# A change to a kernel

A Trainium2 kernel in raw Bass. Each change is traced through the code before it is run; then its result is given, and at the end why.

## The inputs

From the reference program:

~~~python
kernel_name = 'mk_xattn_ffn_d1_seqx_r4_22b2cf'
~~~

The reference program's inputs, by name, type and shape:

~~~text
x: float32 [16, 256, 256]
ctx_1024: float32 [16, 120, 256]
L0_xattn_Wq: float32 [256, 256]
L0_xattn_bq: float32 [256]
L0_xattn_Wk: float32 [256, 256]
L0_xattn_bk: float32 [256]
L0_xattn_Wv: float32 [256, 256]
L0_xattn_bv: float32 [256]
L0_ffn_Wr: float32 [8, 256]
L0_ffn_br: float32 [8]
L0_ffn_W1: float32 [8, 1024, 256]
L0_ffn_b1: float32 [8, 1024]
L0_ffn_W2: float32 [8, 256, 1024]
L0_ffn_b2: float32 [8, 256]
L0_ffn_ln_w: float32 [256]
L0_ffn_ln_b: float32 [256]
~~~

## The kernel

This version passes the check below. Parts that the changes do not touch are left out, as marked.

~~~python
from contextlib import ExitStack
import concourse.bass as bass
from concourse import mybir
F32 = mybir.dt.float32
F16 = mybir.dt.float16
BF16 = mybir.dt.bfloat16
I32 = mybir.dt.int32
U32 = mybir.dt.uint32
ALU = mybir.AluOpType
ACT = mybir.ActivationFunctionType
AX = mybir.AxisListType
P = 128
EPS_LN = 1e-5
EPS_FFN = 1e-12
W_SCALE = 64.0
def at_least(eng, sem, n):
    if not (isinstance(n, int) and n <= 0):
        eng.wait_ge(sem, n)
def alone(eng, sem, n, tally):
    if not (isinstance(n, int) and n <= 0):
        eng.wait_ge(sem, n)
        eng.sem_inc(tally, 1)
def build(nc, x, ctx_in, Wq, bq, Wk, bk, Wv, bv, Wr, br, W1, b1, W2, b2, ln_w, ln_b, out):
    NB, SQ, D = x.shape
    SK = ctx_in.shape[1]
    E, FF, _ = W1.shape
    KD = D // P
    KF = FF // P
    TJ = SQ // P
    NT = NB * TJ
    TOK = NB * SQ
    TOPK = 2
    TB = 2
    BT = TB * P
    FULL = TOPK * TOK // BT
    SHORT = E - 1
    BLOCKS = FULL + SHORT
    HALF = FULL // 2
    PER_EXPERT = TOK // P
    UNITS = E * PER_EXPERT + E * TB
    QUAD = 2
    SCALE = float(D) ** -0.5
    assert KD == 2 and TJ == 2 and NB == 2 * E and FULL % 4 == 0 and SHORT % 2 == 1 and SK <= P
    FIELDS = 3
    slot_table = nc.dram_tensor("slot_table", (UNITS * P, FIELDS), I32).ap()
    tokens_dram = nc.dram_tensor("tokens_dram", (TOK, D), F32).ap()
    z_rows = nc.dram_tensor("z_rows", (TOK + UNITS * P, D), F32).ap()
# ... lines 48 to 55 left out
    with ExitStack() as stack:
        def sb(name, shape, dt=F32):
            return stack.enter_context(nc.sbuf_tensor(name, shape, dt))
        def sem(name):
            return stack.enter_context(nc.semaphore(name))
        def sem2(name):
            return [sem(f"{name}{i}") for i in range(2)]
        WE = KF * D
# ... lines 64 to 68 left out
        ident = sb("ident", [P, P])
        ones = sb("ones", [P, P])
        before = sb("before", [P, P], BF16)
# ... lines 72 to 77 left out
        wvt = sb("wvt", [P, KD, D])
# ... lines 79 to 96 left out
        PADS = -(-UNITS // P)
        pad_home = [late_hi[:, 1024:], late_hi[:, 1024 + FIELDS * P:], late_lo[:, 3 * KD * D:]]
        pad_rows = [pad_home[i][:, 0:FIELDS * P].bitcast(I32).rearrange("p (q c) -> p q c", c=FIELDS) for i in range(PADS)]
        ctx_sb = [sb(f"ctx_sb{i}", [P, D]) for i in range(2)]
# ... lines 101 to 105 left out
        xn = [sb(f"xn{i}", [P, TJ, D]) for i in range(2)]
        xn2 = [sb(f"xn2_{i}", [P, TJ, D]) for i in range(2)]
        xnt = sb("xnt", [P, KD, SQ])
        work = sb("work", [P, KD * SQ + 2 * KD * SK + 2 * D + 2 * SK + TJ * SK + TJ * P + 64])
        cut = [0]
        def piece(rows, cols):
            cut[0] += cols
            return work[0:rows, cut[0] - cols:cut[0]]
        xn2t = piece(P, KD * SQ).rearrange("p (k q) -> p k q", k=KD)
        ctxt = piece(P, KD * SK).rearrange("p (k s) -> p k s", k=KD)
# ... lines 116 to 120 left out
        rinv = sb("rinv", [P, TJ])
# ... lines 122 to 162 left out
        def by_batch(t):
            return t[:, :].bitcast(F32).rearrange("p (b j d) -> p b j d", b=NB, j=TJ)
# ... lines 165 to 173 left out
        bank = [stack.enter_context(nc.psum_tensor(f"bank{i}", [P, 512], F32)) for i in range(8)]
        b_x = bank[0][:, :].rearrange("p (k q) -> p k q", k=KD)
        b_ctxt = bank[1][:, 0:KD * SK].rearrange("p (k s) -> p k s", k=KD)
        b_kt = bank[1][:, 256:256 + KD * SK].rearrange("p (k s) -> p k s", k=KD)
        b_v = bank[2][0:SK, 0:D]
        b_s = bank[3][:, 0:TJ * SK].rearrange("p (j s) -> p j s", j=TJ)
        b_pt = bank[3][0:SK, 256:512].rearrange("p (j q) -> p j q", j=TJ)
        b_o = bank[4][:, :].rearrange("p (j d) -> p j d", j=TJ)
        b_lg = bank[5][:, 0:TJ * E].rearrange("p (j e) -> p j e", j=TJ)
        b_rank = bank[5][:, 64:64 + TJ * E].rearrange("p (j e) -> p j e", j=TJ)
        b_w = [bank[6][:, :], bank[7][:, :]]
        f_h = bank[0:4]
        f_x = bank[4][:, :].rearrange("p (k q) -> p k q", k=KD)
        f_y = [bank[5 + t][:, 0:D] for t in range(TB)]
        HB = len(f_h)
        def tiles(m):
            return 1 if isinstance(m, int) and m >= HALF else TB
        def landed(m):
            return 16 * (TB * HALF + m - HALF) if isinstance(m, int) and m > HALF else 16 * TB * m
# ... lines 193 to 205 left out
        ctx_loaded = sem2("ctx_loaded")
        w_loaded = sem2("w_loaded")
        dve_self = sem("dve_self")
        xn_ready = sem("xn_ready")
        stats_ready = sem("stats_ready")
        rn_ready = sem("rn_ready")
        xn2_ready = sem("xn2_ready")
        xn2_stored = sem2("xn2_stored")
        ctxt_mm = sem("ctxt_mm")
        ctxt_ready = sem("ctxt_ready")
        k_mm = sem("k_mm")
        kt_ready = sem("kt_ready")
        v_mm = sem("v_mm")
        v_ready = sem("v_ready")
        xt_mm = sem("xt_mm")
        xnt_ready = sem("xnt_ready")
# ... lines 222 to 226 left out
        o_mm = sem("o_mm")
        x1_ready = sem("x1_ready")
        x2t_mm = sem("x2t_mm")
        xn2t_ready = sem("xn2t_ready")
        lg_mm = sem("lg_mm")
# ... lines 232 to 275 left out
        max_self = sem("max_self")
# ... lines 277 to 279 left out
        N_SMALL = 6
        PEEL = 8
        GROUPS = 3
        LATE = 4
        SLOTS = (1, 3)
        ROUTED = 64
# ... lines 286 to 298 left out
        def late_groups(do, first, end):
            for n in range(first, end):
                do(NB + 5 + n // 4, None, n % 4)
        def steps(eng, step, last):
            def one(m, u):
                back = []
                for d in range(6):
                    t = 2 * m + u
                    inside = not isinstance(t, int) or 0 <= t - d < NB
                    back.append((m - (d + 1 - u) // 2, (u + d) % 2) if inside else None)
                step(2 * m + u, u, *back)
            for t in range(PEEL):
                one(t // 2, t % 2)
            with eng.Fori(PEEL // 2, NB // 2) as m:
                one(m, 0)
                one(m, 1)
            for t in range(NB, NB + last):
                one(t // 2, t % 2)
        @block.sync
        def _(sp):
            def load_rows_in(m, p):
                b = 2 * m + p
                at_least(sp, x_loaded[p], 16 * m)
                sp.dma_start(x1[:, bass.ds(b, 1), :, :].rearrange("p a j d -> p (a j) d"), x_v[:, bass.ds(b, 1), :, :].rearrange("p a j d -> p (a j) d")).then_inc(x_loaded[p], 16)
                at_least(sp, ctxt_mm, b - 1)
                sp.dma_start(ctx_sb[p][0:SK, :], ctx_v[:, bass.ds(b, 1), :].rearrange("p a d -> p (a d)")).then_inc(ctx_loaded[p], 16)
            def load_weights(m, p):
                b = 2 * m + p
                at_least(sp, w_mm, GROUPS * (b - 1))
                if p:
                    dst = stage[1][:, :].rearrange("p (k f) -> p k f", k=KD)[:, :, 0:GROUPS * 2 * P]
                    src = w2_v[:, bass.ds(m, 1), :, 0:GROUPS * 2 * P]
                else:
                    dst = stage[0][:, 0:GROUPS * 2 * D].rearrange("p (c d) -> p c d", d=D)
                    src = w1_v[:, bass.ds(m, 1), 0:GROUPS * 2, :]
                sp.dma_start(dst, src.rearrange("p a c d -> p (a c) d")).then_inc(w_loaded[p], 16)
            def load_late(r):
                sp.wait_ge(w_mm, GROUPS * (NB - 1) if r == 0 else GROUPS * NB + 4 * (r - 1))
                e = slice(4 * (r % 2), 4 * (r % 2) + 4)
                if r < 2:
                    dst = stage[r % 2][:, :].rearrange("p (e c d) -> p e c d", e=4, d=D)
                    src = w1_v[:, e, GROUPS * 2:, :]
                else:
                    dst = stage[r % 2][:, :].rearrange("p (e k f) -> p e k f", e=4, k=KD)
                    src = w2_v[:, e, :, GROUPS * 2 * P:]
                for a in range(4):
                    ins = sp.dma_start(dst[:, a], src[:, a]).then_inc(w_loaded[r % 2], 16)
# ... lines 346 to 361 left out
            load_weights(0, 1)
            def step(t, u, measure, project, attend, renorm, route, publish):
                ahead = measure is not None and not (isinstance(t, int) and t < 2)
                if ahead:
                    load_rows_in(*measure)
                if isinstance(t, int) and t in (NB, NB + 1, NB + 3):
                    load_late((NB, NB + 1, NB + 3).index(t))
                if route is not None:
                    mr, pr = route
                    r = 2 * mr + pr
                    sp.wait_ge(xn2_ready, r + 1)
                    sp.dma_start(tok_v[:, bass.ds(r, 1), :, :].rearrange("p a j d -> p (a j) d"), xn2[pr][:, :, :]).then_inc(xn2_stored[pr], 16)
                    sp.dma_start(z_v[:, bass.ds(r, 1), :, :].rearrange("p a j d -> p (a j) d"), xn2[pr][:, :, :]).then_inc(xn2_stored[pr], 16)
                if ahead:
                    load_weights(*measure)
            steps(sp, step, 4)
            load_late(3)
            sp.wait_ge(ctxt_mm, NB)
            sp.dma_start(lnb_bc[:, :], ln_b.partition_broadcast(P)).then_inc(shift_loaded, 16)
            for p in range(2):
                sp.wait_ge(published[p], ROUTED * NB // 2)
            sp.wait_ge(blocks_ready, 1)
            def load_rows(m, p):
                j = 2 * m + p
                at_least(sp, idx_loaded[p], 16 * m)
                tb = tiles(m)
                r = sp.value_load(row[0:1, bass.ds(j, 1)], min_val=0, max_val=UNITS - tb)
                sp.dma_start(idx_all[:, bass.ds(j, 1), 0:tb, :].rearrange("p a j c -> p (a j c)"),
                             slot_table[bass.ds(r * P, tb * P), :].rearrange("(p j) c -> p (j c)", j=tb)).then_inc(idx_loaded[p], 16)
# ... lines 391 to 417 left out
        def _(pool):
# ... lines 419 to 441 left out
            def then_self(ins):
                tick[0] += 1
                ins.then_inc(pool_self, 1)
                pool.wait_ge(pool_self, tick[0])
            def norm(count, mean, var, nmu, ve, half, scale, shift, eps, ready):
                nc.gpsimd.tensor_scalar(nmu, mean, -1.0, None, ALU.mult)
                nc.gpsimd.tensor_scalar(ve, var, eps, None, ALU.add).then_inc(norm_self, 1)
                pool.wait_ge(norm_self, 2 * count + 1)
                nc.gpsimd.tensor_tensor(scale, ve, half, ALU.pow).then_inc(norm_self, 1)
                pool.wait_ge(norm_self, 2 * count + 2)
                nc.gpsimd.tensor_tensor(shift, nmu, scale, ALU.mult).then_inc(ready, 1)
            def step(t, u, measure, project, attend, renorm, route, publish):
                if measure is not None or renorm is not None:
                    w = slice(0 if measure is not None else 1, 2 if renorm is not None else 1)
                    at_least(pool, xn_ready, min(t - 1, NB) if isinstance(t, int) else t - 1)
                    at_least(pool, xn2_ready, t - 4)
                    alone(pool, stats_ready, t + 1, tally_pool)
                    norm(t, mv[u][:, w, :, 0], mv[u][:, w, :, 1], nmu[u][:, w, :], ve[u][:, w, :], minus_half[:, w, :],
                         rn[u][:, w, 0, :], rn[u][:, w, 1, :], EPS_LN, rn_ready)
                if publish is not None:
                    m, p = publish
                    b = 2 * m + p
                    n = TJ * TOPK
                    if isinstance(b, int) and b == 0:
                        pool.wait_ge(table_blank, 16 * PADS)
                    at_least(pool, published[p], ROUTED * m)
                    nc.gpsimd.tensor_copy(rows_now[p][:, :, 0:2], ids[:, bass.ds(b * n, n), :]).then_inc(rows_copied, 1)
                    pool.wait_ge(rows_copied, b + 1)
                    alone(pool, leads_ready, b + 1, tally_pool)
                    alone(pool, slots_ready, b + 1, tally_pool)
                    for a in range(n):
                        nc.gpsimd.indirect_dma_start(
                            out=slot_table, out_offset=bass.IndirectOffsetOnAxis(ap=slots[p][:, a:a + 1], axis=0),
                            in_=rows_now[p][:, a, :], in_offset=None).then_inc(published[p], 16)
# ... lines 476 to 491 left out
            def give(m, p):
# ... lines 493 to 502 left out
                for t in range(tb):
                    nc.gpsimd.indirect_dma_start(
                        out=z_rows, out_offset=bass.IndirectOffsetOnAxis(ap=sidx[p][:, t:t + 1], axis=0),
                        in_=y_sb[p][:, t, :], in_offset=None, compute_op=ALU.add).then_inc(scattered[p], 16)
            pool.wait_ge(blocks_ready, 1)
            pool.wait_ge(setup_ev, 5)
# ... lines 509 to 533 left out
            def root(q):
                s = slice(QUAD * q, QUAD * (q + 1))
                pool.wait_ge(ve3_ready, q + 1)
                nc.gpsimd.tensor_tensor(rs3[:, s, :], ve3[:, s, :], half3, ALU.pow).then_inc(rs3_ready, 1)
            def add_rows(b):
                pool.wait_ge(zw_ready, b + 1)
                nc.gpsimd.tensor_tensor(o_all[:, b, :, :], zw_all[:, b, :, :], x1[:, b, :, :], ALU.add).then_inc(o_ready, 1)
            root(0)
            root(1)
# ... lines 543 to 549 left out
        def _(pe):
# ... lines 551 to 563 left out
            for c in range(KD):
                nc.tensor.transpose(bank[4][:, c * E:(c + 1) * E], wr_in[:, c * P:(c + 1) * P], ident[0:E, 0:E])
            nc.tensor.transpose(bank[4][:, 64:64 + E * KF], b1_in, ident[0:E * KF, 0:E * KF]).then_inc(setup_mm, 1)
            pe.wait_ge(bq_spread, 1)
            for c in range(KD):
# ... lines 569 to 580 left out
            def transpose_group(t, project, i):
                if group_of(t, project, i) is None:
                    return
                n, w, p, second_w, e, g, starts = group_of(t, project, i)
                if starts:
                    pe.wait_ge(w_loaded[p], 16 * (e + 1) if project is not None else 16 * (E + 4 * (second_w + 1)))
                at_least(pe, wlo_ready, n - 1)
                for q in range(4):
                    c, k = q // 2, q % 2
                    if project is not None:
                        c += 2 * g
                        col = k * FF + c * P if second_w else c * D + k * P
                    else:
                        col = (e % 4) * 4 * P + (k * 2 * P + c * P if second_w else c * D + k * P)
                    ins = nc.tensor.transpose(b_w[w][:, q * P:(q + 1) * P], stage[p][:, col:col + P], ident[:, :])
                ins.then_inc(w_mm, 1)
            def turned(out, src, count):
                for k in range(KD):
                    for j in range(TJ):
                        ins = nc.tensor.transpose(out[:, k, j * P:(j + 1) * P], src[:, j, k * P:(k + 1) * P], ident[:, :])
                ins.then_inc(count, 1)
            def step(t, u, measure, project, attend, renorm, route, publish):
                if attend is not None:
                    ma, pa = attend
                    a = 2 * ma + pa
                    pe.wait_ge(xnt_ready, a + 1)
                    pe.wait_ge(kt_ready, a + 1)
                    pe.wait_ge(v_ready, a + 1)
                    at_least(pe, pt_ready, a)
                    for j in range(TJ):
                        for k in range(KD):
                            ins = nc.tensor.matmul(b_s[:, j, :], xnt[:, k, j * P:(j + 1) * P], kt[:, k, :],
                                                   start=(k == 0), stop=(k == KD - 1))
                    ins.then_inc(s_mm, 1)
                if project is not None:
                    m, p = project
                    b = 2 * m + p
                    pe.wait_ge(ctx_loaded[p], 16 * (m + 1))
                    at_least(pe, kt_ready, b)
                    for k in range(KD):
                        ins = nc.tensor.transpose(b_ctxt[:, k, :], ctx_sb[p][0:SK, k * P:(k + 1) * P], ident[0:SK, 0:SK])
                    ins.then_inc(ctxt_mm, 1)
                transpose_group(t, project, 0)
                if route is not None:
                    mr, pr = route
                    r = 2 * mr + pr
                    pe.wait_ge(xn2_ready, r + 1)
                    pe.wait_ge(xnt_ready, min(t - 1, NB) if isinstance(t, int) else t - 1)
                    turned(b_x, xn2[pr], x2t_mm)
                if project is not None:
                    pe.wait_ge(ctxt_ready, b + 1)
                    at_least(pe, v_ready, b)
                    for k in range(KD):
                        ins = nc.tensor.matmul(b_v, ctxt[:, k, :], wvt[:, k, :], start=(k == 0), stop=(k == KD - 1))
                    ins.then_inc(v_mm, 1)
                if publish is not None:
                    mk, pk = publish
                    pe.wait_ge(chosen_ready, 2 * mk + pk + 1)
                    at_least(pe, seen_ready, 2 * mk + pk)
                    nc.tensor.matmul(b_rank[:, 0, :], before[:, :], chosen[:, 0, :], start=True, stop=False)
                    nc.tensor.matmul(b_rank[:, 0, :], ones_bf[:, :], seen[:, :], start=False, stop=True)
                    nc.tensor.matmul(b_rank[:, 1, :], before[:, :], chosen[:, 1, :], start=True, stop=False)
                    nc.tensor.matmul(b_rank[:, 1, :], ones_bf[:, :], chosen[:, 0, :], start=False, stop=False)
                    nc.tensor.matmul(b_rank[:, 1, :], ones_bf[:, :], seen[:, :], start=False, stop=True).then_inc(rank_mm, 1)
                if project is not None:
                    pe.wait_ge(xn_ready, b + 1)
                    at_least(pe, xn2t_ready, b - 2)
                    turned(b_x, xn[p], xt_mm)
                if project is not None:
                    for c in range(KD):
                        for k in range(KD):
                            ins = nc.tensor.matmul(b_kt[:, c, :], mt[:, k, c * P:(c + 1) * P], ctxt[:, k, :],
                                                   start=(k == 0), stop=(k == KD - 1))
                    ins.then_inc(k_mm, 1)
                if attend is not None:
                    pe.wait_ge(exp_ready, a + 1)
                    for j in range(TJ):
                        ins = nc.tensor.transpose(b_pt[:, j, :], probs[:, j, :], ident[:, :])
                    ins.then_inc(pt_mm, 1)
                transpose_group(t, project, 1)
                if route is not None:
                    pe.wait_ge(xn2t_ready, r + 1)
                    at_least(pe, slot_self, 5 * r - 4)
                    for j in range(TJ):
                        for k in range(KD):
                            ins = nc.tensor.matmul(b_lg[:, j, :], xn2t[:, k, j * P:(j + 1) * P], wrt[:, k, :],
                                                   start=(k == 0), stop=(k == KD - 1))
                    ins.then_inc(lg_mm, 1)
                if attend is not None:
                    pe.wait_ge(pt_ready, a + 1)
                    at_least(pe, x1_ready, a)
                    for j in range(TJ):
                        ins = nc.tensor.matmul(b_o[:, j, :], pt[:, j, :], v_sb[pa], start=True, stop=True)
                    ins.then_inc(o_mm, 1)
                transpose_group(t, project, 2)
                transpose_group(t, project, 3)
            steps(pe, step, 5)
            pe.wait_ge(seen_ready, NB)
            pe.wait_ge(slots_ready, NB)
            nc.tensor.matmul(bank[5][:, 0:E], ones_bf[:, :], seen[:, :], start=True, stop=True).then_inc(count_mm, 1)
            late_groups(transpose_group, 0, 8)
            pe.wait_ge(blocks_ready, 1)
            def turn(m, p):
                j = 2 * m + p
                pe.wait_ge(gathered[p], landed(m + 1))
                at_least(pe, xlo_ready, j)
                for k in range(KD):
                    for t in range(tiles(m)):
                        ins = nc.tensor.transpose(f_x[:, k, t * P:(t + 1) * P], xg[p][:, t, k * P:(k + 1) * P], ident[:, :])
                ins.then_inc(xg_mm, 1)
            def weights_at(m, p):
                return pe.value_load(woff[0:1, bass.ds(2 * m + p, 1)], min_val=0, max_val=(E - 1) * WE)
            def up(m, p, at, after):
# ... lines 694 to 710 left out
                return later
            def down(m, p, at, after=None, turned=None):
                j = 2 * m + p
                later = None
# ... lines 715 to 731 left out
            def pair(m):
                at = up(m, 1, weights_at(m, 1), (m, 0))
                at = down(m, 0, at, (m + 1, 0), turned=(m + 1, 0))
                at = up(m + 1, 0, at, (m, 1))
                down(m, 1, at, turned=(m + 1, 1))
            LAST = BLOCKS // 2 - 1
# ... lines 738 to 752 left out
        def _(act):
# ... lines 754 to 759 left out
            nc.scalar.copy(wrt[:, :, :], bank[4][:, 0:KD * E].rearrange("p (k e) -> p k e", k=KD))
            nc.scalar.copy(b1t[:, :], bank[4][:, 64:64 + E * KF]).then_inc(setup_ev, 1)
            act.wait_ge(setup_mm, 5)
            nc.scalar.copy(w_bias[:, :], bank[5][:, 0:KD])
            nc.scalar.mul(c_col[:, :], bank[5][:, 4:5], SCALE / D).then_inc(setup_ev, 1)
            act.wait_ge(setup_ev, 3)
            act.wait_ge(lift_ready, 1)
            for c in range(KD):
                nc.scalar.activation(mt[:, c, :], mt[:, c, :], ACT.Identity, bias=lift[:, c:c + 1], scale=SCALE)
            nc.scalar.activation(g_col[:, :], bank[5][:, 2:4], ACT.Identity, bias=c_col[:, 0:1], scale=SCALE).then_inc(setup_ev, 2)
            act.wait_ge(setup_ev, 5)
            act.wait_ge(table_blank, 16 * PADS)
            def high_part(t, project, i):
                if group_of(t, project, i) is None:
                    return
                n, w, p, second_w, e, g, starts = group_of(t, project, i)
                act.wait_ge(w_mm, n + 1)
                dst = w2hi if second_w else w1hi
                nc.scalar.activation(dst[:, bass.ds(e * WE + g * 512, 512)], b_w[w], ACT.Copy,
                                     scale=W_SCALE).then_inc(whi_ready, 1)
            def normalised(out, batch, u, which, done):
                for j in range(TJ):
                    ins = nc.scalar.activation(out[:, j, :], x1[:, bass.ds(batch, 1), j, :].rearrange("p a d -> p (a d)"),
                                               ACT.Identity, bias=rn[u][:, which, 1, j:j + 1], scale=rn[u][:, which, 0, j:j + 1])
                ins.then_inc(done, 1)
            def step(t, u, measure, project, attend, renorm, route, publish):
                if project is not None:
                    m, p = project
                    b = 2 * m + p
                    act.wait_ge(ctxt_mm, b + 1)
                    nc.scalar.copy(ctxt[:, :, :], b_ctxt).then_inc(ctxt_ready, 1)
                if route is not None:
                    mr, pr = route
                    r = 2 * mr + pr
                    act.wait_ge(x2t_mm, r + 1)
                    at_least(act, lg_mm, r)
                    nc.scalar.copy(xn2t[:, :, :], b_x).then_inc(xn2t_ready, 1)
                if attend is not None:
                    ma, pa = attend
                    a = 2 * ma + pa
                    act.wait_ge(max_ready, a + 1)
                    for j in range(TJ):
                        ins = nc.scalar.activation(probs[:, j, :], b_s[:, j, :], ACT.Exp, bias=neg[:, j:j + 1],
                                                   accum_out=psum_p[:, j:j + 1])
                    ins.then_inc(exp_ready, 1)
                high_part(t, project, 0)
                if project is not None:
                    act.wait_ge(xt_mm, b + 1)
                    nc.scalar.activation(xnt[:, :, :], b_x, ACT.Copy, bias=1.0).then_inc(xnt_ready, 1)
                if project is not None:
                    act.wait_ge(k_mm, b + 1)
                    for c in range(KD):
                        ins = nc.scalar.activation(kt[:, c, :], b_kt[:, c, :], ACT.Identity, bias=g_col[:, c:c + 1])
                    ins.then_inc(kt_ready, 1)
                if attend is not None:
                    act.wait_ge(pt_mm, a + 1)
                    nc.scalar.copy(pt[:, :, :], b_pt).then_inc(pt_ready, 1)
                high_part(t, project, 1)
                if measure is not None:
                    mn, pn = measure
                    act.wait_ge(rn_ready, t + 1)
                    at_least(act, xt_mm, t - 1)
                    normalised(xn[pn], 2 * mn + pn, u, 0, xn_ready)
                high_part(t, project, 2)
                if renorm is not None:
                    ms, ps = renorm
                    n = 2 * ms + ps
                    act.wait_ge(rn_ready, t + 1)
                    at_least(act, x2t_mm, n - 1)
                    at_least(act, xn2_stored[ps], 32 * ms)
                    normalised(xn2[ps], n, u, 1, xn2_ready)
                high_part(t, project, 3)
            steps(act, step, 5)
            late_groups(high_part, 0, 2)
            nc.scalar.activation(c_col[:, :], c_col[:, :], ACT.Gelu)
            late_groups(high_part, 2, 8)
            def x_high(m, p):
                j = 2 * m + p
                act.wait_ge(xg_mm, j + 1)
                at_least(act, h_mm, HB * j)
                bt = tiles(m) * P
                nc.scalar.copy(xhi[:, :, 0:bt], f_x[:, :, 0:bt]).then_inc(xhi_ready, 1)
            def gelu(m, p, q):
                j = 2 * m + p
                act.wait_ge(h_mm, HB * j + q + 1)
                if q == 0:
                    act.wait_ge(b1_staged, j + 1)
                at_least(act, split_ready, HB * (j - 1) + q + 1)
                bt = tiles(m) * P
                for c in (2 * q, 2 * q + 1):
                    ins = nc.scalar.activation(h32[:, c * bt:(c + 1) * bt], f_h[q][:, (c % 2) * bt:(c % 2 + 1) * bt],
                                               ACT.Gelu, bias=b1s[p][:, c:c + 1], scale=1.0 / W_SCALE)
                ins.then_inc(gelu_ready, 1)
            def lead_tanh(m, p):
                j = 2 * m + p
                act.wait_ge(idx_loaded[p], 16 * (m + 1))
                at_least(act, gates_ready, j - 1)
                nc.scalar.activation(half_tanh[p][:, 0:tiles(m)], idx_f[:, bass.ds(j, 1), 0:tiles(m), 2].rearrange("p a j -> p (a j)"),
                                     ACT.Tanh, scale=0.5).then_inc(tanh_ready, 1)
            def ahead(m1, p1, m2, p2):
                for q in range(HB):
                    gelu(m1, p1, q)
                lead_tanh(m1, p1)
                x_high(m2, p2)
# ... lines 864 to 879 left out
            def scale_rows(b):
                act.wait_ge(rs3_ready, b // QUAD + 1)
                act.wait_ge(zc_ready, b + 1)
                for j in range(TJ):
                    ins = nc.scalar.activation(zw_all[:, b, j, :], z_all[:, b, j, :], ACT.Identity, scale=rs3[:, b, j:j + 1])
                ins.then_inc(zw_ready, 1)
# ... lines 886 to 888 left out
        def _(dve):
            tick = [0]
            def chain(ins):
                tick[0] += 1
                ins.then_inc(dve_self, 1)
                dve.wait_ge(dve_self, tick[0])
# ... lines 895 to 900 left out
            chain(nc.vector.tensor_tensor(lift[:, :], w_bias[:, :], row_sum[:, :], ALU.subtract))
            nc.vector.tensor_scalar(lift[:, :], lift[:, :], SCALE / D, None, ALU.mult).then_inc(lift_ready, 1)
            def low_part(t, project, i):
                if group_of(t, project, i) is None:
                    return
                n, w, p, second_w, e, g, starts = group_of(t, project, i)
                dve.wait_ge(whi_ready, n + 1)
                hi, lo = (w2hi, w2lo) if second_w else (w1hi, w1lo)
                col = bass.ds(e * WE + g * 512, 512)
                nc.vector.scalar_tensor_tensor(out=lo[:, col], in0=b_w[w], scalar=W_SCALE, in1=hi[:, col],
                                               op0=ALU.mult, op1=ALU.subtract).then_inc(wlo_ready, 1)
            def rows_of(batch, j):
                return x1[:, bass.ds(batch, 1), j, :].rearrange("p a d -> p (a d)")
            def step(t, u, measure, project, attend, renorm, route, publish):
# ... lines 915 to 933 left out
                if publish is not None:
                    dve.wait_ge(rank_mm, k + 1)
                    nc.vector.tensor_tensor(slot_e[:, :, :], b_rank, slot0[:, :].unsqueeze(1).to_broadcast([P, TJ, E]), ALU.add).then_inc(slot_self, 1)
                    dve.wait_ge(chosen_ready, k + 1)
                    nc.vector.tensor_tensor(seen[:, :], seen[:, :], chosen[:, 0, :], ALU.add).then_inc(slot_self, 1)
                if publish is not None:
                    dve.wait_ge(slot_self, 5 * k + 2)
                    nc.vector.tensor_tensor(seen[:, :], seen[:, :], chosen[:, 1, :], ALU.add).then_inc(seen_ready, 1)
                    for j in range(TJ):
                        ins = nc.vector.tensor_tensor(prod[:, j, :, :], oh[:, j, :, :],
# ... lines 944 to 951 left out
                if publish is not None:
                    dve.wait_ge(slot_self, 5 * k + 4)
                    nc.vector.tensor_reduce(slotf[:, :], prod[:, :, :, :].rearrange("p j k e -> p (j k) e"), AX.X, ALU.add).then_inc(slot_self, 1)
                low_part(t, project, 0)
                if publish is not None:
                    at_least(dve, published[pk], ROUTED * mk)
                    dve.wait_ge(slot_self, 5 * k + 5)
                    nc.vector.tensor_copy(slots[pk][:, :], slotf[:, :]).then_inc(slots_ready, 1)
                if project is not None:
                    dve.wait_ge(v_mm, b + 1)
                    if isinstance(b, int) and b == 0:
                        dve.wait_ge(setup_ev, 5)
                    nc.vector.tensor_tensor(v_sb[p], b_v, bv_bc[0:SK, :], ALU.add).then_inc(v_ready, 1)
                if attend is not None:
                    dve.wait_ge(exp_ready, a + 1)
                    nc.vector.reciprocal(rinv[:, :], psum_p[:, :]).then_inc(max_self, 1)
                if route is not None:
                    dve.wait_ge(lg_mm, r + 1)
                    nc.vector.tensor_tensor(lg[:, :, :], b_lg, br_bc[:, :].unsqueeze(1).to_broadcast([P, TJ, E]), ALU.add).then_inc(top_self, 1)
                low_part(t, project, 1)
                if route is not None:
                    alone(dve, top_self, 5 * r + 1, tally_dve)
                    for j in range(TJ):
                        ins = nc.vector.max(mx[:, j, :], lg[:, j, :])
                    ins.then_inc(top_self, 1)
                if attend is not None:
                    dve.wait_ge(o_mm, a + 1)
                    dve.wait_ge(max_self, a + 1)
                    for j in range(TJ):
                        ins = nc.vector.scalar_tensor_tensor(out=rows_of(a, j), in0=b_o[:, j, :], scalar=rinv[:, j:j + 1],
                                                             in1=rows_of(a, j), op0=ALU.mult, op1=ALU.add)
                    ins.then_inc(x1_ready, 1)
                if route is not None:
                    alone(dve, top_self, 5 * r + 2, tally_dve)
                    for j in range(TJ):
                        ins = nc.vector.max_index(ix[:, j, :], mx[:, j, :], lg[:, j, :])
                    ins.then_inc(top_self, 1)
                    at_least(dve, published[pr], ROUTED * mr)
                    nc.vector.tensor_tensor(leads[pr][:, :, 0], mx[:, :, 0], mx[:, :, 1], ALU.subtract)
                    nc.vector.tensor_tensor(leads[pr][:, :, 1], mx[:, :, 1], mx[:, :, 0], ALU.subtract).then_inc(leads_ready, 1)
                    dve.wait_ge(top_self, 5 * r + 3)
                    nc.vector.tensor_copy(ixf[:, :, :], ix[:, :, 0:TOPK]).then_inc(top_self, 1)
                low_part(t, project, 2)
                if route is not None:
                    dve.wait_ge(top_self, 5 * r + 4)
                    nc.vector.tensor_tensor(oh[:, :, :, :].rearrange("p j k e -> p (j k) e"),
                                            iota8[:, :].unsqueeze(1).to_broadcast([P, TJ * TOPK, E]),
                                            ixf[:, :, :].rearrange("p j k -> p (j k)").unsqueeze(2).to_broadcast([P, TJ * TOPK, E]),
                                            ALU.is_equal).then_inc(top_self, 1)
                if route is not None:
                    dve.wait_ge(top_self, 5 * r + 5)
                    nc.vector.tensor_tensor(chosen[:, :, :], oh[:, :, 0, :], oh[:, :, 1, :], ALU.add).then_inc(chosen_ready, 1)
                low_part(t, project, 3)
            steps(dve, step, 5)
            dve.wait_ge(count_mm, 1)
            chain(nc.vector.tensor_scalar(cnt, bank[5][:, 0:E], float(P - 1), None, ALU.add))
            chain(nc.vector.tensor_scalar(units_i, cnt, P.bit_length() - 1, None, ALU.arith_shift_right))
            chain(nc.vector.tensor_scalar(odd_i, units_i, 1, None, ALU.bitwise_and))
            nc.vector.tensor_copy(units, units_i)
# ... lines 1011 to 1043 left out
            def x_low(m, p):
                j = 2 * m + p
                dve.wait_ge(xhi_ready, j + 1)
                bt = tiles(m) * P
                nc.vector.tensor_tensor(xlo[:, :, 0:bt], f_x[:, :, 0:bt], xhi[:, :, 0:bt], ALU.subtract).then_inc(xlo_ready, 1)
            def split(m, p, parts=range(HB)):
                j = 2 * m + p
                bt = tiles(m) * P
                for q in parts:
                    s = slice(q * 2 * bt, (q + 1) * 2 * bt)
                    dve.wait_ge(gelu_ready, HB * j + q + 1)
                    at_least(dve, y_mm, HB * (j - 1) + q + 1)
                    nc.vector.tensor_copy(hhi[:, s], h32[:, s]).then_inc(hhi_ready, 1)
                    dve.wait_ge(hhi_ready, HB * j + q + 1)
                    nc.vector.tensor_tensor(hlo[:, s], h32[:, s], hhi[:, s], ALU.subtract).then_inc(split_ready, 1)
            def y_out(m, p):
# ... lines 1060 to 1062 left out
                nc.vector.tensor_scalar(gates[p][:, 0:tiles(m)], half_tanh[p][:, 0:tiles(m)], 0.5, 0.5, ALU.mult,
                                        ALU.add).then_inc(gates_ready, 1)
                dve.wait_ge(y_mm, HB * (j + 1))
                at_least(dve, scattered[p], landed(m))
# ... lines 1067 to 1075 left out
            def shift_rows(b):
                nc.vector.tensor_tensor(x1[:, bass.ds(b, 1), :, :].rearrange("p a j d -> p (a j) d"),
                                        x1[:, bass.ds(b, 1), :, :].rearrange("p a j d -> p (a j) d"),
                                        lnb_bc[:, :].unsqueeze(1).to_broadcast([P, TJ, D]), ALU.add).then_inc(x1_shifted, 1)
            def ahead(m1, p1, m2, p2):
                split(m1, p1, range(HB // 2))
                x_low(m2, p2)
                split(m1, p1, range(HB // 2, HB))
# ... lines 1084 to 1091 left out
            dve.wait_ge(shift_loaded, 16)
            dve.wait_ge(xn2_ready, NB)
            with dve.Fori(1, HALF - 1) as m:
                ahead(m, 1, m + 1, 0)
# ... lines 1096 to 1112 left out
            def gauge(q):
# ... lines 1114 to 1124 left out
                dve.wait_ge(stats3, q + 1)
                nc.vector.tensor_scalar(ve3[:, s, :], mv3[:, s, :, 1], EPS_FFN, None, ALU.add).then_inc(ve3_ready, 1)
            def center(b):
                for j in range(TJ):
                    ins = nc.vector.scalar_tensor_tensor(out=z_all[:, b, j, :], in0=z_all[:, b, j, :], scalar=mv3[:, b, j, 0:1],
                                                         in1=lnw_bc[:, :], op0=ALU.subtract, op1=ALU.mult)
                ins.then_inc(zc_ready, 1)
# ... lines 1132 to 1136 left out
_INS = ['x', 'ctx_1024', 'L0_xattn_Wq', 'L0_xattn_bq', 'L0_xattn_Wk', 'L0_xattn_bk', 'L0_xattn_Wv', 'L0_xattn_bv',
        'L0_ffn_Wr', 'L0_ffn_br', 'L0_ffn_W1', 'L0_ffn_b1', 'L0_ffn_W2', 'L0_ffn_b2', 'L0_ffn_ln_w', 'L0_ffn_ln_b']
_OUTS = [((16, 256, 256), 'float32')]
def kernel(**inputs):
# ... lines 1141 to 1146 left out
    for name in _INS:
        a = _np.ascontiguousarray(inputs[name])
        arrays[f"in_{name}_dram"] = a
        args.append(nc.dram_tensor(f"in_{name}_dram", a.shape, _mybir.dt.from_np(a.dtype), kind="ExternalInput").ap())
    for i, (shape, dtype) in enumerate(_OUTS):
        dt = _mybir.dt.from_np(_np.dtype(dtype))
        args.append(nc.dram_tensor(f"out_{i}_dram", shape, dt, kind="ExternalOutput").ap())
# ... lines 1154 to 1158 left out
~~~

## The check

Each version is built for the chip and then run in the instruction-level simulator with its race detector on. The run must end, and the outputs must be finite and agree with the reference within bounds. A version can fail by a data race, a semaphore race, a deadlock, NaN or inf, wrong values, a read of memory that it has not written, or a refusal by the build. The simulator fills memory that was never written with NaN and refuses most reads of bytes that still belong to an earlier tile.

## Change 1, to the kernel above

~~~diff
--- before.py
+++ after.py
@@ -179,8 +179,9 @@
         b_s = bank[3][:, 0:TJ * SK].rearrange("p (j s) -> p j s", j=TJ)
         b_pt = bank[3][0:SK, 256:512].rearrange("p (j q) -> p j q", j=TJ)
         b_o = bank[4][:, :].rearrange("p (j d) -> p j d", j=TJ)
-        b_lg = bank[5][:, 0:TJ * E].rearrange("p (j e) -> p j e", j=TJ)
-        b_rank = bank[5][:, 64:64 + TJ * E].rearrange("p (j e) -> p j e", j=TJ)
+        b_x2 = bank[5][:, :].rearrange("p (k q) -> p k q", k=KD)
+        b_lg = bank[2][:, 320:320 + TJ * E].rearrange("p (j e) -> p j e", j=TJ)
+        b_rank = bank[2][:, 384:384 + TJ * E].rearrange("p (j e) -> p j e", j=TJ)
         b_w = [bank[6][:, :], bank[7][:, :]]
         f_h = bank[0:4]
         f_x = bank[4][:, :].rearrange("p (k q) -> p k q", k=KD)
@@ -625,14 +626,10 @@
                     mr, pr = route
                     r = 2 * mr + pr
                     pe.wait_ge(xn2_ready, r + 1)
-                    pe.wait_ge(xnt_ready, min(t - 1, NB) if isinstance(t, int) else t - 1)
-                    turned(b_x, xn2[pr], x2t_mm)
+                    turned(b_x2, xn2[pr], x2t_mm)
                 if project is not None:
-                    pe.wait_ge(ctxt_ready, b + 1)
-                    at_least(pe, v_ready, b)
-                    for k in range(KD):
-                        ins = nc.tensor.matmul(b_v, ctxt[:, k, :], wvt[:, k, :], start=(k == 0), stop=(k == KD - 1))
-                    ins.then_inc(v_mm, 1)
+                    pe.wait_ge(xn_ready, b + 1)
+                    turned(b_x, xn[p], xt_mm)
                 if publish is not None:
                     mk, pk = publish
                     pe.wait_ge(chosen_ready, 2 * mk + pk + 1)
@@ -642,11 +639,13 @@
                     nc.tensor.matmul(b_rank[:, 1, :], before[:, :], chosen[:, 1, :], start=True, stop=False)
                     nc.tensor.matmul(b_rank[:, 1, :], ones_bf[:, :], chosen[:, 0, :], start=False, stop=False)
                     nc.tensor.matmul(b_rank[:, 1, :], ones_bf[:, :], seen[:, :], start=False, stop=True).then_inc(rank_mm, 1)
+                transpose_group(t, project, 1)
                 if project is not None:
-                    pe.wait_ge(xn_ready, b + 1)
-                    at_least(pe, xn2t_ready, b - 2)
-                    turned(b_x, xn[p], xt_mm)
-                if project is not None:
+                    pe.wait_ge(ctxt_ready, b + 1)
+                    at_least(pe, v_ready, b)
+                    for k in range(KD):
+                        ins = nc.tensor.matmul(b_v, ctxt[:, k, :], wvt[:, k, :], start=(k == 0), stop=(k == KD - 1))
+                    ins.then_inc(v_mm, 1)
                     for c in range(KD):
                         for k in range(KD):
                             ins = nc.tensor.matmul(b_kt[:, c, :], mt[:, k, c * P:(c + 1) * P], ctxt[:, k, :],
@@ -657,7 +656,6 @@
                     for j in range(TJ):
                         ins = nc.tensor.transpose(b_pt[:, j, :], probs[:, j, :], ident[:, :])
                     ins.then_inc(pt_mm, 1)
-                transpose_group(t, project, 1)
                 if route is not None:
                     pe.wait_ge(xn2t_ready, r + 1)
                     at_least(pe, slot_self, 5 * r - 4)
@@ -666,13 +664,13 @@
                             ins = nc.tensor.matmul(b_lg[:, j, :], xn2t[:, k, j * P:(j + 1) * P], wrt[:, k, :],
                                                    start=(k == 0), stop=(k == KD - 1))
                     ins.then_inc(lg_mm, 1)
+                transpose_group(t, project, 2)
                 if attend is not None:
                     pe.wait_ge(pt_ready, a + 1)
                     at_least(pe, x1_ready, a)
                     for j in range(TJ):
                         ins = nc.tensor.matmul(b_o[:, j, :], pt[:, j, :], v_sb[pa], start=True, stop=True)
                     ins.then_inc(o_mm, 1)
-                transpose_group(t, project, 2)
                 transpose_group(t, project, 3)
             steps(pe, step, 5)
             pe.wait_ge(seen_ready, NB)
@@ -788,12 +786,6 @@
                     b = 2 * m + p
                     act.wait_ge(ctxt_mm, b + 1)
                     nc.scalar.copy(ctxt[:, :, :], b_ctxt).then_inc(ctxt_ready, 1)
-                if route is not None:
-                    mr, pr = route
-                    r = 2 * mr + pr
-                    act.wait_ge(x2t_mm, r + 1)
-                    at_least(act, lg_mm, r)
-                    nc.scalar.copy(xn2t[:, :, :], b_x).then_inc(xn2t_ready, 1)
                 if attend is not None:
                     ma, pa = attend
                     a = 2 * ma + pa
@@ -803,9 +795,16 @@
                                                    accum_out=psum_p[:, j:j + 1])
                     ins.then_inc(exp_ready, 1)
                 high_part(t, project, 0)
+                if route is not None:
+                    mr, pr = route
+                    r = 2 * mr + pr
+                    act.wait_ge(x2t_mm, r + 1)
+                    at_least(act, lg_mm, r)
+                    nc.scalar.copy(xn2t[:, :, :], b_x2).then_inc(xn2t_ready, 1)
                 if project is not None:
                     act.wait_ge(xt_mm, b + 1)
                     nc.scalar.activation(xnt[:, :, :], b_x, ACT.Copy, bias=1.0).then_inc(xnt_ready, 1)
+                high_part(t, project, 1)
                 if project is not None:
                     act.wait_ge(k_mm, b + 1)
                     for c in range(KD):
@@ -814,7 +813,6 @@
                 if attend is not None:
                     act.wait_ge(pt_mm, a + 1)
                     nc.scalar.copy(pt[:, :, :], b_pt).then_inc(pt_ready, 1)
-                high_part(t, project, 1)
                 if measure is not None:
                     mn, pn = measure
                     act.wait_ge(rn_ready, t + 1)
@@ -957,6 +955,7 @@
                     at_least(dve, published[pk], ROUTED * mk)
                     dve.wait_ge(slot_self, 5 * k + 5)
                     nc.vector.tensor_copy(slots[pk][:, :], slotf[:, :]).then_inc(slots_ready, 1)
+                low_part(t, project, 1)
                 if project is not None:
                     dve.wait_ge(v_mm, b + 1)
                     if isinstance(b, int) and b == 0:
@@ -968,19 +967,11 @@
                 if route is not None:
                     dve.wait_ge(lg_mm, r + 1)
                     nc.vector.tensor_tensor(lg[:, :, :], b_lg, br_bc[:, :].unsqueeze(1).to_broadcast([P, TJ, E]), ALU.add).then_inc(top_self, 1)
-                low_part(t, project, 1)
                 if route is not None:
                     alone(dve, top_self, 5 * r + 1, tally_dve)
                     for j in range(TJ):
                         ins = nc.vector.max(mx[:, j, :], lg[:, j, :])
                     ins.then_inc(top_self, 1)
-                if attend is not None:
-                    dve.wait_ge(o_mm, a + 1)
-                    dve.wait_ge(max_self, a + 1)
-                    for j in range(TJ):
-                        ins = nc.vector.scalar_tensor_tensor(out=rows_of(a, j), in0=b_o[:, j, :], scalar=rinv[:, j:j + 1],
-                                                             in1=rows_of(a, j), op0=ALU.mult, op1=ALU.add)
-                    ins.then_inc(x1_ready, 1)
                 if route is not None:
                     alone(dve, top_self, 5 * r + 2, tally_dve)
                     for j in range(TJ):
@@ -991,7 +982,6 @@
                     nc.vector.tensor_tensor(leads[pr][:, :, 1], mx[:, :, 1], mx[:, :, 0], ALU.subtract).then_inc(leads_ready, 1)
                     dve.wait_ge(top_self, 5 * r + 3)
                     nc.vector.tensor_copy(ixf[:, :, :], ix[:, :, 0:TOPK]).then_inc(top_self, 1)
-                low_part(t, project, 2)
                 if route is not None:
                     dve.wait_ge(top_self, 5 * r + 4)
                     nc.vector.tensor_tensor(oh[:, :, :, :].rearrange("p j k e -> p (j k) e"),
@@ -1001,6 +991,14 @@
                 if route is not None:
                     dve.wait_ge(top_self, 5 * r + 5)
                     nc.vector.tensor_tensor(chosen[:, :, :], oh[:, :, 0, :], oh[:, :, 1, :], ALU.add).then_inc(chosen_ready, 1)
+                low_part(t, project, 2)
+                if attend is not None:
+                    dve.wait_ge(o_mm, a + 1)
+                    dve.wait_ge(max_self, a + 1)
+                    for j in range(TJ):
+                        ins = nc.vector.scalar_tensor_tensor(out=rows_of(a, j), in0=b_o[:, j, :], scalar=rinv[:, j:j + 1],
+                                                             in1=rows_of(a, j), op0=ALU.mult, op1=ALU.add)
+                    ins.then_inc(x1_ready, 1)
                 low_part(t, project, 3)
             steps(dve, step, 5)
             dve.wait_ge(count_mm, 1)
~~~

### Trace

1. Hunks in order.
 - Views: `b_x2` takes all of bank 5. `b_lg` moves to bank 2 columns 320:336, `b_rank` to bank 2 columns 384:400. `b_v` stays in bank 2, columns 0:256.
 - PE: x2 transposes go to `b_x2` without the `xnt_ready` wait; the xn transposes move up and lose `xn2t_ready`; the `b_v` matmul moves after rank and group 1; groups 1 and 2 move up.
 - ACT: the `xn2t` copy reads `b_x2` after `high_part` 0; `high_part` 1 precedes `kt`.
 - DVE: `low_part` 1 precedes the `v_sb` add; `low_part` 2 and the `x1` update move down.

2. Stage numbers. From `steps`, at step t: project b=t-1, attend a=t-2, renorm t-3, route r=t-4, publish k=t-5. NB=16 and E=8, so every stage runs from t=5 to t=15.

3. Is `b_x2` overwritten before ACT has read it? In step t-1 PE waited `xn2t_ready, r + 1` before its lg matmuls, and matmuls start and complete in program order. At t=5 the transpose for r=1 follows the wait for `xn2t_ready` 1. Closed. The setup reads of bank 5 feed `setup_ev`, and ACT passes `act.wait_ge(setup_ev, 5)` before its steps; the first `b_x2` write, at t=4, depends on ACT's normalised rows. The final count matmul into bank 5 follows the last lg wait, so it is ordered too.

4. Is `b_x` overwritten early, with `xn2t_ready` gone? Only xn uses it now. At step t the attend branch waits `xnt_ready, a + 1` = b, which is ACT's read for b-1. At t=1, b=0 has no predecessor. ACT's `xnt` overwrite waits `xt_mm, b + 1`, queued on PE after the score matmuls that read the old `xnt`. Both hold.

5. Can the new order deadlock? PE group 1 precedes v and k; ACT `high_part` 1 precedes `kt`; DVE `low_part` 1 precedes the v add. PE group 1 has n=3b+1 (GROUPS is 3; `group_of` is left out, but `load_weights` counts three per batch), so it waits `wlo_ready` 3b, the previous step's last. Group 2 waits 3b+1, DVE's `low_part` 0, which needs only group 0. The `x1` update waits on `o_mm`, and PE's o needs `pt_ready` and an older `x1_ready`. No cycle appears in the printed lines; part of DVE's step is left out.

6. Bank 2 at t=5: b=4, r=1, k=0. PE waits `chosen_ready` 1 and writes `b_rank`, incrementing `rank_mm` to 1. DVE answers with `dve.wait_ge(rank_mm, k + 1)` and reads `b_rank` into `slot_e`, raising `slot_self` to 1. What keeps PE from writing `b_v`, in the same bank, during that read?
 PE's waits after rank: group 1 waits `wlo_ready` 12, finished in DVE's step 4, before this read; then `ctxt_ready` 5, an ACT copy independent of rank; then `v_ready` 4, from step 4. None covers this step's `slot_e`. PE's v matmul and DVE's rank read are unordered.

7. Do disjoint columns save it? The Trainium skill's PSUM page states that TensorE writing and VectorE reading the same bank and quadrant at once is a `PSUM_COLLISION`, even at disjoint columns, and says to guard by bank × quadrant. `b_rank` covers 128 partitions and `b_v` SK partitions from 0, so they share at least quadrant 0. The conflict is real.

8. A second pair: DVE reads `b_v` in the `v_sb` add, after `v_mm`. PE then runs k, waits `exp_ready`, runs pt, and before lg waits `xn2t_ready, r + 1` and `slot_self, 5 * r - 4`. At r=1 that is 1, which is exactly this step's `slot_e`: it orders the rank read before lg, but `slot_e` precedes the `v_sb` add on DVE. No `v_ready, b + 1` wait stands before lg, so the lg write into bank 2 is unordered with the `b_v` read. At t=4, r=0, the `slot_self` wait is -4 and skipped; the same pair is already open there with b=3.

9. A middle trip, t=10, has b=9, k=5, r=6: v waits `v_ready` 9 and lg waits `slot_self` 26, leaving the same gaps. At t=17 project is absent and bank 2 holds only lg and rank, ordered by `chosen_ready` and `slot_self`.

10. Accumulation: each rank, v and lg group finishes before the next starts on PE, so `start=True` clears no open group. Values would be right absent a collision.

11. Weighing: the buffers `b_x` and `b_x2` are ordered and no wait cycle was found. Bank 2 is now shared by `b_v`, `b_rank` and `b_lg` without waits between PE's writes and DVE's reads, first at t=4 (lg against the `b_v` read), then from t=5 also v against the rank read. The forecast is a PSUM bank conflict reported as a data race.

Verdict before the run: it fails with a data race (chance of passing: 7 in 100).

### Result

The version failed with a data race.

~~~text
PsumBankConflict: PSUM bank conflict (core 0): DVE READ(bank2) and the earlier PE WRITE(bank2) both use PSUM bank 2, partitions 0-31, and nothing orders them: the earlier instruction is PE instruction #143 and engine DVE is only synchronized with PE instructions through #133.
Prior Instruction I-1835 :  PE Matmult out=[dt.float32@bank2_set+328:[[512, 128], [1, 8]]] in=[dt.float32@wrt_set+8:[[16, 128], [1, 8]], dt.float32@work_set+384:[[2304, 128], [1, 128]]] start_tensor_calc=False stop_tensor_calc=True tile_size=(128, 128) tile_position=(0, 0)  update:S[lg_mm]++1
Current Instruction I-7527 : DVE TensorTensor wait:S[v_mm]>=4 out=[dt.float32@work_set+1248:[[2304, 120], [1, 256]]] in=[dt.float32@bank2_set:[[512, 120], [1, 256]], dt.float32@bv_bc_set:[[256, 120], [1, 256]]] op=AluOpType.add  update:S[v_ready]++1
~~~

## Trying a fix

Step 8 found it: `lg_mm`'s PE write at `bank2_set+328` is `b_lg` for j=1, and the DVE read waiting `v_mm>=4` is b=3 at t=4. PE needs `v_ready` b+1 before lg. Step 6's pair needs `slot_self` 5k+1 before v.

~~~diff
--- before.py
+++ after.py
@@ -643,4 +643,6 @@
                 if project is not None:
                     pe.wait_ge(ctxt_ready, b + 1)
+                    if publish is not None:
+                        pe.wait_ge(slot_self, 5 * (2 * mk + pk) + 1)
                     at_least(pe, v_ready, b)
                     for k in range(KD):
@@ -659,4 +661,6 @@
                 if route is not None:
                     pe.wait_ge(xn2t_ready, r + 1)
+                    if project is not None:
+                        pe.wait_ge(v_ready, b + 1)
                     at_least(pe, slot_self, 5 * r - 4)
                     for j in range(TJ):
~~~

The two waits put DVE's `b_rank` read before the v write and its `b_v` read before the lg write. The next rank write waits `chosen_ready`, raised after the v and lg reads. DVE reaches both counts with `rank_mm`, group 1 and `v_mm`, all issued by PE before the wait that needs them, so no cycle appears. The remaining risk is the left-out part of DVE's step, or another fault of the reordering that this one hid. Chance of passing: 86 in 100.

The patched version passed the check.

The run confirms that the two waits together pass the check; neither was run alone, and the patched version was not run on a chip. The patch cures the fault by ordering: v follows the rank read, and lg follows the `b_v` read. It keeps the bank layout and the reordering of change 1, and gives up the overlap of PE's v and lg matmuls, and of what follows them on PE, with those two DVE reads.

## Why change 1 failed

The rule that decides the case is the one that step 7 takes from the Trainium skill's PSUM page: accesses by two different engines must be ordered by bank × quadrant, not by column. Before change 1, `b_v` had bank 2 to itself in these steps, so `at_least(pe, v_ready, b)` before the next v write was enough, and lg in bank 5 needed no wait for the `v_sb` add.

The kernel would go wrong on a chip if the write and the read overlap in time: the page gives error 1004 and wrong reads.

The trace in hindsight. The forecast was right. Step 8 decided it: it found lg against the `b_v` read and placed it first at t=4, as the message shows.

The counts it rests on hold when recounted: 5*0-4 = -4, 5*1-4 = 1, 5*6-4 = 26 = 5*5+1, and group 1 at b=4 waits 12.

Step 6's pair, v against the rank read at t=5, is open by the printed lines, but the failed run stopped earlier and did not show it. The patched version orders it too, so no run shows that pair alone. Step 5 leaned on the left-out `group_of` and part of DVE's step; the failed run left its deadlock question open past t=4, and the patched version, with the same order and two more waits, ran to the end.

To carry over. When a change moves a PSUM view into a bank that another view uses, list every PE write and every DVE or ACT read or write of that bank, and find what orders each pair of accesses by two different engines that share a quadrant, disjoint columns included; check the first trip, where an `at_least` count may be skipped.
